# A change to a kernel

A Trainium2 kernel in raw Bass for eight cores. Each change is traced through the code before it is run; then its result is given, and at the end why.

## The inputs

From the reference program:

~~~python
kernel_name = 'mk_seq_postln_d1_jaxref_1024_66a343'
def setup_inputs(seed: int = 0):
    np.random.seed(seed)
    _w = jnp.asarray
    def _L0_attn_setup():
        import jax, jax.numpy as jnp
        import numpy as np
        B, N, D, H, BS = (4, 4096, 1024, 16, 64)
        key = jax.random.key(seed)
        ks = jax.random.split(key, 5)
        s = 0.02
        w = lambda k: jax.random.normal(k, (D, D), dtype=jnp.float32) * s
        return {'x': jax.random.normal(ks[0], (B, N, D), dtype=jnp.float32), 'Wq': w(ks[1]), 'bq': jnp.zeros((D,), jnp.float32), 'Wk': w(ks[2]), 'bk': jnp.zeros((D,), jnp.float32), 'Wv': w(ks[3]), 'bv': jnp.zeros((D,), jnp.float32), 'Wo': w(ks[4]), 'bo': jnp.zeros((D,), jnp.float32), 'global_indices': jnp.array([0, N // BS - 1], dtype=jnp.int32)}
    _L0_attn_in = _L0_attn_setup()
    def _L0_ffn_setup():
        import jax, jax.numpy as jnp
        import numpy as np
        B, S, D, H, E, K = (4, 2048, 1024, 4096, 4, 2)
        key = jax.random.key(seed)
        ks = jax.random.split(key, 7)
        s1 = 1.0 / np.sqrt(D)
        s2 = 1.0 / np.sqrt(H)
        return {'x': jax.random.normal(ks[0], (B, S, D), jnp.float32), 'w1': jax.random.uniform(ks[1], (E, D, H), jnp.float32, -s1, s1), 'b1': jax.random.uniform(ks[2], (E, H), jnp.float32, -s1, s1), 'w2': jax.random.uniform(ks[3], (E, H, D), jnp.float32, -s2, s2), 'b2': jax.random.uniform(ks[4], (E, D), jnp.float32, -s2, s2), 'wr': jax.random.uniform(ks[5], (D, E), jnp.float32, -s1, s1), 'br': jax.random.uniform(ks[6], (E,), jnp.float32, -s1, s1)}
    _L0_ffn_in = _L0_ffn_setup()
    _d = {
        "L0_attn_x": _L0_attn_in["x"],
        "L0_attn_Wq": _L0_attn_in["Wq"],
        "L0_attn_bq": _L0_attn_in["bq"],
        "L0_attn_Wk": _L0_attn_in["Wk"],
        "L0_attn_bk": _L0_attn_in["bk"],
        "L0_attn_Wv": _L0_attn_in["Wv"],
        "L0_attn_bv": _L0_attn_in["bv"],
        "L0_attn_Wo": _L0_attn_in["Wo"],
        "L0_attn_bo": _L0_attn_in["bo"],
        "L0_attn_global_indices": _L0_attn_in["global_indices"],
        "L0_ffn_w1": _L0_ffn_in["w1"],
        "L0_ffn_b1": _L0_ffn_in["b1"],
        "L0_ffn_w2": _L0_ffn_in["w2"],
        "L0_ffn_b2": _L0_ffn_in["b2"],
        "L0_ffn_wr": _L0_ffn_in["wr"],
        "L0_ffn_br": _L0_ffn_in["br"],
    }
    _x0 = _d["L0_attn_x"]
    _d["L0_attn_x"] = jax.random.normal(jax.random.fold_in(jax.random.key(seed), 1), (16, 2048, 1024), dtype=_x0.dtype)
    del _x0
    return _d
~~~

## The kernel

This version passes the check below. Parts that the changes do not touch are left out, as marked.

~~~python
from contextlib import ExitStack
import numpy as np
import concourse.bass as bass
import concourse.mybir as mybir
from concourse.bass_utils import run_bass_kernel_spmd
F32 = mybir.dt.float32
BF16 = mybir.dt.bfloat16
U32 = mybir.dt.uint32
AF = mybir.ActivationFunctionType
ALU = mybir.AluOpType
AX = mybir.AxisListType
N_CORES = 8
B_CORE = 2
SEQ = 2048
D = 1024
NH = 16
DH = 64
BS = 64
NB = SEQ // BS
E = 4
HID = 4096
TOK = B_CORE * SEQ
NPR = 8
NCH = SEQ // 128
NBLK = TOK // 128
TILE = 512
NFULL, NHALF = 14, 7
ORDER = ("F",) * NFULL + ("H",) * NHALF
NT = len(ORDER)
NQ = [4 if o == "F" else 2 for o in ORDER]
QC = [sum(NQ[:j]) for j in range(NT + 1)]
CS_HC = (1, 3, 4, 6, 7)
CAP = TOK
VT = 40
GROUPS = ((0, 8), (8, 8), (16, 8), (24, 6), (30, 2))
XLD = [(kind, NCH * b + c) for b in range(B_CORE) for kind in "wo" for c in range(NCH)]
XIDX = {key: i for i, key in enumerate(XLD)}
TRASH = 512
SEMS = (
    "const", "vi", "cst_ld", "bo_ld", "bvb_ld", "wv_ld", "wo_ld", "wqk_ld0", "wqk_ld1",
    "xt_ld0", "xt_ld1", "xt_ld2", "xt_ld3", "bq8", "init_st", "wrb_ld", "rp_ld", "won_ld", "sm3", "wo_ps", "wow", "xws", "lg_ps", "lg_rd",
    "pp_ps0", "pp_ps1", "pp_ev0", "pp_ev1", "vg_cp", "g_cp", "gq_cp",
    "s_ps", "mx", "exp", "t_ps", "pt_ev", "pv_ps", "rz", "nrm", "ctx",
    "rmx", "rrz",
    "ct_ps", "ct_ev", "o_ps", "r_add", "bst", "agg", "lnv", "rstd", "nmr", "x1",
    "xr_ld0", "xr_ld1", "xr_ld2", "bo_s", "bo3", "cvt", "acc_st0", "acc_st1", "acc_st2", "xs_st0", "xs_st1",
# ... lines 47 to 55 left out
def build_program(g_gather, g_keep):
    NK = len(g_keep)
    nc = bass.Bass("TRN2", target_bir_lowering=False)
    def hbm(name, shape, dt, kind="Internal"):
        return nc.dram_tensor(name, shape, dt, kind=kind).ap()
    IN = "ExternalInput"
# ... lines 62 to 87 left out
    S = {n: es.enter_context(nc.semaphore(n)) for n in SEMS}
    def sb(es_, name, shape, dtype):
        return es_.enter_context(nc.sbuf_tensor(name, shape, dtype))
    def psum(name, shape, dtype):
        return es.enter_context(nc.psum_tensor(name, shape, dtype))
    ident = sb(es, "ident", [128, 128], BF16)
# ... lines 94 to 123 left out
    es_a = ExitStack()
    wv = sb(es_a, "wv_sb", [128, 8 * D], BF16)
    wqk = [sb(es_a, f"wqk_sb{i}", [128, 2 * D], BF16) for i in range(2)]
    xT = sb(es_a, "xT_sb", [128, 8 * SEQ], BF16)
    kT = [sb(es_a, f"kT{i}", [128, SEQ], BF16) for i in range(2)]
    V = sb(es_a, "V", [128, NCH * NH * 65], BF16)
    qT = [sb(es_a, f"qT{i}", [128, SEQ], BF16) for i in range(2)]
    wo = sb(es_a, "wo_sb", [128, 8 * D], BF16)
    ctx = sb(es_a, "ctx", [128, NCH * D], BF16)
    kTg = [sb(es_a, f"kTg{i}", [128, 128], BF16) for i in range(2)]
    qTg = [sb(es_a, f"qTg{i}", [128, 128], BF16) for i in range(2)]
    vg = sb(es_a, "vg", [128, NH * 65], BF16)
    bv_b = sb(es_a, "bv_b", [128, D], BF16)
    bo3 = sb(es_a, "bo3", [128, D], BF16)
    bqk = sb(es_a, "bqk_sb", [128, 16], F32)
    bq8 = sb(es_a, "bq8", [128, 8], F32)
    nmx = [sb(es_a, f"nmx{i}", [128, 4], F32) for i in range(3)]
    rzt = sb(es_a, "rzt", [128, 4], F32)
    rmx4 = sb(es_a, "rmx4", [128, 4], F32)
    rnmx = sb(es_a, "rnmx", [128, 2], F32)
    rrzt = sb(es_a, "rrzt", [128, 1], F32)
    ctxT = [sb(es_a, f"ctxT{i}", [128, D], BF16) for i in range(2)]
    xr = [sb(es_a, f"xr{i}", [128, D], F32) for i in range(3)]
    xb16 = [sb(es_a, f"xb16_{i}", [128, D], BF16) for i in range(2)]
    junk = sb(es_a, "junk", [128, D], BF16)
    with ExitStack() as e1:
        P = [sb(e1, f"P{i}", [128, 640], BF16) for i in range(3)]
        PT = [sb(e1, f"PT{i}", [128, 640], BF16) for i in range(2)]
        P_row = sb(e1, "P_row", [128, SEQ], BF16)
        PT_row = sb(e1, "PT_row", [128, SEQ], BF16)
        ntmp = [sb(e1, f"ntmp{i}", [128, 256], F32) for i in range(2)]
    es_a.close()
    wr_b = wv.bitcast(F32)
    won = ctx[:, 8 * D:16 * D]
# ... lines 158 to 187 left out
    psP = [psum("psP0", [128, 512], F32), psum("psP1", [128, 512], F32)]
    psPb = [t.bitcast(BF16) for t in psP]
    psS = psum("psS", [128, 2048], F32)
    psT = psum("psT", [128, 1024], BF16)
    psV = psum("psV", [128, 512], F32)
    gateF = tab.bitcast(F32)
    ddF = dd.bitcast(F32)
    NPAIRS = NPR * B_CORE
    RANKS_AT = {}
    for g, (k0, nb) in enumerate(GROUPS):
        RANKS_AT.setdefault(min(k0 + nb, k0 - k0 % NCH + NCH - 1), []).append(g)
    def n_acc(i):
        return sum(1 for j in range(i % 3, i + 1, 3) if XLD[j][0] == "o")
    def next_rows(j, hf, q):
        n2 = NQ[j + 1] if j + 1 < NT else 0
        at = NQ[j] * hf + q
        return [q2 for q2 in range(n2) if max(0, 2 * NQ[j] - 1 - n2 + q2) == at]
    R1_STEP = {3: 0, 4: 1, 5: 2, 6: 3}
    R2_STEP = {7: 0, 8: 1, 9: 2, 10: 3}
    RT_STEP = {12: 0, 13: 1}
    RV_STEP = 15
    POS = {}
    nbank = [0, 0]
    def put(key, bank):
        POS[key] = (bank, nbank[bank])
        nbank[bank] += 1
    def kq_in_pair(n):
        return (n + 1) % NPR != 0
    def kq_part(n, c):
        m, s = (n + 1, c - 2) if c >= 2 else (n, c + 14)
        if m % NPR == 0 or m >= NPAIRS:
            return None
        return m, (s // 2) % 4, s // 8, s % 2
    def put_kq(n):
        for tt in range(4):
            put(("k", n, tt), 0)
            put(("q", n, tt), 1)
    def put_v(b):
        for c in range(NCH):
            put(("v", b, c, 0), 0)
            put(("v", b, c, 1), 1)
# ... lines 229 to 255 left out
    def kq_col(t, which, dc):
        return wqk[t % 2][:, 1024 * which + 128 * dc:1024 * which + 128 * dc + 128]
    def vcol(c, h):
        return V[:, (NH * c + h) * 65:(NH * c + h) * 65 + 65]
    glob = set(g_keep)
    def plain_parts(c):
        keep = [g for g in (2 * c, 2 * c + 1) if g not in glob]
        if len(keep) == 2:
            return 0, 128
        if len(keep) == 0:
            return None
        return (0, 64) if keep[0] % 2 == 0 else (64, 128)
# ... lines 268 to 283 left out
        def load_x(i):
            if i >= 3:
                kind, k = XLD[i - 3]
                if kind == "w":
                    sp.wait_ge(S["xws"], E * (k + 1))
                else:
                    sp.wait_ge(S[f"acc_st{i % 3}"], 32 * n_acc(i - 3))
            k = XLD[i][1]
            sp.dma_start(xr[i % 3][:, :], x_h[128 * k:128 * k + 128, :]).then_inc(S[f"xr_ld{i % 3}"], 16)
# ... lines 293 to 344 left out
    def run_gpsimd(gp):
        def load_wqk(n):
            if n >= 2:
                for w in range(2):
                    bank, m = POS[("kq"[w], n - 2, 3)]
                    gp.wait_ge(S[f"pp_ps{bank}"], m + 1)
            gp.dma_start(wqk[n % 2][:, :], wqk_h[n % NPR]).then_inc(S[f"wqk_ld{n % 2}"], 16)
        def load_xT(b):
            for t in range(4):
                gp.dma_start(xT[:, 4096 * t:4096 * t + 4096], xT_h[b][t]).then_inc(S[f"xt_ld{t}"], 16)
        load_wqk(0)
        load_xT(0)
        gp.dma_start(wv[:, :], wv_h).then_inc(S["wv_ld"], 16)
        gp.dma_start(bv_b[:, :], bv_h.partition_broadcast(128)).then_inc(S["bvb_ld"], 16)
        gp.memset(ones_bf[:, :], 1.0)
        gp.memset(ones32[:, :], 1.0)
        gp.memset(ident[:, :], 0.0)
        gp.memset(epsc[:, :], 1e-5)
        gp.memset(mcar[:, :], 0.0)
        gp.memset(mcar_bf[:, :], 0.0)
        for e in range(E):
            gp.memset(wts4[:, e:e + 1], float(E - e))
            gp.memset(ebase[:, e:e + 1], float(CAP * e))
        gp.memset(V[:, :].rearrange("p (c k) -> p c k", k=65)[:, :, 64:65], 1.0)
# ... lines 369 to 379 left out
        gp.memset(bo3[:, :], 0.0)
        gp.memset(vinit, 0).then_inc(S["vi"], 1)
        gp.wait_ge(S["vi"], 1)
        gp.iota(vinit.rearrange("p (t q w) -> p t q w", q=4, w=2)[:, :, :, 0], [[0, VT], [128, 4]],
                base=TOK, channel_multiplier=1).then_inc(S["vi"], 1)
        gp.affine_select(out=ident[:, :], in_=ident[:, :], compare_op=ALU.not_equal, fill=1.0,
                         base=0, pattern=[[-1, 128]], channel_multiplier=1)
        gp.affine_select(out=ltri[:, :], in_=ones_bf[:, :], compare_op=ALU.is_gt, fill=0.0,
                         base=0, pattern=[[1, 128]], channel_multiplier=-1).then_inc(S["const"], 1)
        jobs = [(w, s, k, e) for e in range(E) for k in range(8)
                for w, s in ((w1_h, w1s), (w2_h, w2s))]
        def cast(i):
            src, dst, k, e = jobs[i]
            gp.dma_start(dst[k][128 * e:128 * e + 128, :],
                         src[k][128 * e:128 * e + 128, :]).then_inc(S["cast0" if e == 0 else "castr"], 16)
        load_wqk(1)
        gp.dma_start(won, won_h).then_inc(S["won_ld"], 16)
        gp.dma_start(wo[:, :], wo_h).then_inc(S["wo_ld"], 16)
        for b in range(B_CORE):
            for pr in range(NPR):
# ... lines 400 to 403 left out
                if pr == NPR - 1 and b + 1 < B_CORE:
# ... lines 405 to 407 left out
                    gp.wait_ge(S["xws"], E * NCH * (b + 1))
                    gp.dma_start(wv[:, :], wv_h).then_inc(S["wv_ld"], 16)
                for i in range(4):
                    cast(4 * n + i)
# ... lines 412 to 418 left out
        def load_tab(j):
            gp.indirect_dma_start(tab[:, 2 * QC[j]:2 * QC[j + 1]], None, vt8 if NQ[j] == 4 else vt4,
                                  bass.IndirectOffsetOnAxis(ap=vidx[:, j:j + 1], axis=0)).then_inc(S["tab_ld"], 16)
        def load_rows(j):
            gp.wait_ge(S["tab_ld"], 16 * (j + 1))
            if j:
                gp.wait_ge(S["ft_ps"], QC[j])
            for q in range(NQ[j]):
                t = 2 * (QC[j] + q)
                gp.indirect_dma_start(xg[:, D * q:D * q + D], None, xs,
                                      bass.IndirectOffsetOnAxis(ap=tab[:, t:t + 1], axis=0)
                                      ).then_inc(S["xg_ld"], 16)
        def load_b1(j):
            if j:
                gp.wait_ge(S["h_act"], 32 * (j - 1) + 1)
            gp.indirect_dma_start(b1g[j % 2][:, :], None, b1_h,
                                  bass.IndirectOffsetOnAxis(ap=widx[:, j:j + 1], axis=0)).then_inc(S["b1_ld"], 16)
        def load_w(dst, srcs, sem, k, j):
            gp.indirect_dma_start(dst[:, 4096 * k:4096 * k + 4096], None, srcs[k],
                                  bass.IndirectOffsetOnAxis(ap=wnew[:, j:j + 1], axis=0),
                                  bounds_check=last_w, oob_is_err=False).then_inc(S[f"{sem}{k}"], 16)
# ... lines 440 to 489 left out
    def run_tensor(pe):
        pe.wait_ge(S["const"], 1)
        def claim(key):
            bank, m = POS[key]
            if m:
                pe.wait_ge(S[f"pp_ev{bank}"], m)
            return bank
        def kq_half(n, tt, which, half):
# ... lines 498 to 507 left out
            if half:
                mm.then_inc(S[f"pp_ps{bank}"], 1)
        def kq_tile(n, tt, which):
            kq_half(n, tt, which, 0)
            kq_half(n, tt, which, 1)
        def v_tile(b, c, half):
            bank = claim(("v", b, c, half))
            if c == 0 and half == 0:
                pe.wait_ge(S["wv_ld"], 16 * (b + 1))
            for dc in range(8):
                o = 4096 * (c // 4) + 512 * dc + 128 * (c % 4)
                mm = pe.matmul(psP[bank][:, :], xT[:, o:o + 128],
                               wv[:, D * dc + 512 * half:D * dc + 512 * half + 512], start=dc == 0, stop=dc == 7)
            mm.then_inc(S[f"pp_ps{bank}"], 1)
        def scores(n, c):
            G = 16 * n + c
            if c == 0:
                bank, m = POS[("k", n, 3)]
                pe.wait_ge(S[f"pp_ev{bank}"], m + 1)
                pe.wait_ge(S["g_cp"], n + 1)
            if c % 4 == 0:
                bank, m = POS[("q", n, c // 4)]
                pe.wait_ge(S[f"pp_ev{bank}"], m + 1)
            if c == 0:
                if n == NPR:
                    pe.wait_ge(S["r_add"], 2 * NCH)
            if G >= 2:
                pe.wait_ge(S["exp"], G - 1)
            lo, hi = (64 * (2 * c - 1)) % SEQ, (64 * (2 * c + 2)) % SEQ
            for u in range(2):
                o = 1024 * (G % 2) + 512 * u
                pe.matmul(psS[:, o + 64:o + 192], qT[n % 2][64 * u:64 * u + 64, 128 * c:128 * c + 128],
                          kT[n % 2][64 * u:64 * u + 64, 128 * c:128 * c + 128], start=True, stop=False)
            for u in range(2):
                o = 1024 * (G % 2) + 512 * u
                pe.matmul(psS[0:64, o:o + 64], qT[n % 2][64 * u:64 * u + 64, 128 * c:128 * c + 64],
                          kT[n % 2][64 * u:64 * u + 64, lo:lo + 64], start=False, stop=False)
                pe.matmul(psS[64:128, o:o + 64], qT[n % 2][64 * u:64 * u + 64, 128 * c + 64:128 * c + 128],
                          kT[n % 2][64 * u:64 * u + 64, hi:hi + 64], start=False, stop=False)
            for u in range(2):
                o = 1024 * (G % 2) + 512 * u
                mm = pe.matmul(psS[:, o + 192:o + 320], qT[n % 2][64 * u:64 * u + 64, 128 * c:128 * c + 128],
                               kTg[n % 2][64 * u:64 * u + 64, :], start=False, stop=True)
            mm.then_inc(S["s_ps"], 1)
        def turn(n, c):
            G = 16 * n + c
            pe.wait_ge(S["exp"], G + 1)
            if G:
                pe.wait_ge(S["pt_ev"], G)
            if c == 0 and n == NPR:
                pe.wait_ge(S["ct_ev"], NCH)
            for u in range(2):
                p = P[G % 3][:, 320 * u:320 * u + 320]
                o = 320 * u
                pe.matmul(psT[:, o:o + 128], p[:, 64:192], ident[:, :], start=True, stop=True, is_transpose=True)
                pe.matmul(psT[64:128, o + 128:o + 192], p[0:64, 0:64], ident[0:64, 0:64], start=True, stop=True,
                          is_transpose=True)
                pe.matmul(psT[0:64, o + 128:o + 192], p[64:128, 0:64], ident[64:128, 64:128], start=True, stop=True,
                          is_transpose=True)
                mm = pe.matmul(psT[:, o + 192:o + 320], p[:, 192:320], ident[:, :], start=True, stop=True,
                               is_transpose=True)
            mm.then_inc(S["t_ps"], 1)
        def values(n, c):
            G = 16 * n + c
            pe.wait_ge(S["pt_ev"], G + 1)
            if G:
                pe.wait_ge(S["nrm"], G)
            if c == 0:
                pe.wait_ge(S["vg_cp"], n // NPR + 1)
                if n == NPR:
                    pe.wait_ge(S["rt_i"], 2)
                    pe.wait_ge(S["lg_rd"], NCH)
            for u in range(2):
                h = 2 * (n % NPR) + u
                t = PT[G % 2][:, 320 * u:320 * u + 320]
                o = 130 * u
                cl, ch = (c - 1) % NCH, (c + 1) % NCH
                pe.matmul(psV[:, o:o + 65], t[:, 0:128], vcol(c, h), start=u == 0, stop=False)
                pe.matmul(psV[64:128, o:o + 65], t[0:64, 128:192], vcol(ch, h)[0:64, :], start=False, stop=False)
                pe.matmul(psV[0:64, o:o + 65], t[64:128, 128:192], vcol(cl, h)[64:128, :], start=False, stop=False)
                mm = pe.matmul(psV[:, o + 65:o + 130], t[:, 192:320], vg[:, 65 * h:65 * h + 65], start=False,
                               stop=u == 1)
            mm.then_inc(S["pv_ps"], 1)
        def row_scores(n, i, j, again):
            bank = claim((("r1", "r2")[again], n, i, j))
            if again == 0 and j == 0 and i == 0:
                pe.wait_ge(S["gq_cp"], n + 1)
            for u in range(2):
                mm = pe.matmul(psP[bank][64 * u:64 * u + 64, :], qTg[n % 2][64 * u:64 * u + 64, 64 * i:64 * i + 64],
                               kT[n % 2][64 * u:64 * u + 64, 512 * j:512 * j + 512], start=True, stop=True)
            mm.then_inc(S[f"pp_ps{bank}"], 1)
        def row_turn(n, i, half):
            bank = claim(("rt", n, i, half))
            for j in (2 * half, 2 * half + 1):
                bank2, m2 = POS[("r2", n, i, j)]
                pe.wait_ge(S[f"pp_ev{bank2}"], m2 + 1)
            for j in range(8):
                ci = 8 * half + j
                mm = pe.matmul(psPb[bank][:, 128 * j:128 * j + 128], P_row[:, 128 * ci:128 * ci + 128],
                               ident[:, :], start=True, stop=True, is_transpose=True)
            mm.then_inc(S[f"pp_ps{bank}"], 1)
        def row_values(n, i):
            bank = claim(("rv", n, i))
            for half in range(2):
                bank2, m2 = POS[("rt", n, i, half)]
                pe.wait_ge(S[f"pp_ev{bank2}"], m2 + 1)
            for u in range(2):
                for ci in range(16):
                    mm = pe.matmul(psP[bank][64 * u:64 * u + 64, 0:65],
                                   PT_row[:, 128 * ci + 64 * u:128 * ci + 64 * u + 64],
                                   vcol(ci, 2 * (n % NPR) + u), start=ci == 0, stop=ci == 15)
            mm.then_inc(S[f"pp_ps{bank}"], 1)
        def ctx_turn(k):
            b, c = k // NCH, k % NCH
            if c == 0:
                pe.wait_ge(S["ctx"], 128 * (b + 1))
                pe.wait_ge(S["pt_ev"], 128 * (b + 1))
                if NK:
                    bank, m = POS[("rv", NPR * b + NPR - 1, NK - 1)]
# ... lines 627 to 629 left out
            for f in range(8):
                mm = pe.matmul(psT[:, 128 * f:128 * f + 128], ctx[:, D * c + 128 * f:D * c + 128 * f + 128],
                               ident[:, :], start=True, stop=True, is_transpose=True)
            mm.then_inc(S["ct_ps"], 1)
        def out_proj(k):
            c = k % NCH
# ... lines 636 to 676 left out
        for tt in range(4):
# ... lines 678 to 742 left out
        def rows_turn(j, q):
            pe.wait_ge(S["xg_ld"], 16 * QC[j + 1])
            if QC[j] + q:
                pe.wait_ge(S["ft_ev"], QC[j] + q)
            else:
                pe.wait_ge(S["ct_ev"], NBLK)
            for dc in range(8):
                mm = pe.matmul(psT[:, 128 * dc:128 * dc + 128], xg[:, D * q + 128 * dc:D * q + 128 * dc + 128],
                               ident[:, :], start=True, stop=True, is_transpose=True)
            mm.then_inc(S["ft_ps"], 1)
        for q in range(NQ[0]):
            rows_turn(0, q)
        for j in range(NT):
# ... lines 756 to 759 left out
            for hc in range(32):
# ... lines 761 to 765 left out
                for dc in range(8):
                    o = 4096 * (hc // 4) + 512 * dc + 128 * (hc % 4)
                    mm = pe.matmul(psS[:, 512 * (m % 4):512 * (m % 4) + w], w1sb[:, o:o + 128],
                                   xTf[:, TILE * dc:TILE * dc + w], start=dc == 0, stop=dc == 7)
                mm.then_inc(S["h_ps"], 1)
            for hf in range(2):
                for q in range(NQ[j]):
# ... lines 773 to 775 left out
                    for hc in range(32):
# ... lines 777 to 780 left out
                        mm = pe.matmul(psP[s % 2][:, :], hT[:, TILE * hc + 128 * q:TILE * hc + 128 * q + 128],
                                       w2sb[:, 16384 * hf + 512 * hc:16384 * hf + 512 * hc + 512],
                                       start=hc == 0, stop=hc == 31)
                    mm.then_inc(S["y_ps"], 1)
                    for q2 in next_rows(j, hf, q):
                        rows_turn(j + 1, q2)
# ... lines 787 to 789 left out
        for half in range(2):
            pe.matmul(psS[:, 512 * half:512 * half + 512], ones32[:, :], cacc[:, 512 * half:512 * half + 512],
                      start=True, stop=False)
            pe.matmul(psS[:, 512 * half:512 * half + 512], ones32[0:E, :], b2sb[0:E, 512 * half:512 * half + 512],
                      start=False, stop=True).then_inc(S["cs_ps"], 1)
    def run_scalar(ac):
        def q_evac(n, tt):
            bank, m = POS[("q", n, tt)]
            ac.wait_ge(S[f"pp_ps{bank}"], m + 1)
            if n == 0 and tt == 0:
                ac.wait_ge(S["bq8"], 1)
            ac.activation(qT[n % 2][:, 512 * tt:512 * tt + 512], psP[bank][:, :], AF.Identity,
                          bias=bq8[:, n % NPR:n % NPR + 1], scale=0.125).then_inc(S[f"pp_ev{bank}"], 1)
        def soft(n, c):
            G = 16 * n + c
            ac.wait_ge(S["mx"], G + 1)
            if G >= 3:
                ac.wait_ge(S["t_ps"], G - 2)
            for u in range(2):
                o = 1024 * (G % 2) + 512 * u
                ac.activation(P[G % 3][:, 320 * u:320 * u + 192], psS[:, o:o + 192], AF.Exp,
                              bias=nmx[G % 3][:, u:u + 1])
                a = ac.activation(P[G % 3][:, 320 * u + 192:320 * u + 320], psS[:, o + 192:o + 320], AF.Exp,
                                  bias=nmx[G % 3][:, 2 + u:3 + u])
            a.then_inc(S["exp"], 1)
        def turned(n, c):
            G = 16 * n + c
            ac.wait_ge(S["t_ps"], G + 1)
            if G >= 2:
                ac.wait_ge(S["pv_ps"], G - 1)
            ac.activation(PT[G % 2][:, :], psT[:, 0:640], AF.Copy).then_inc(S["pt_ev"], 1)
        def row_soft(n, i, j):
            R = NK * n + i
            if j == 0:
                ac.wait_ge(S["rmx"], R + 1)
                if R:
                    before = (n, i - 1) if i else (n - 1, NK - 1)
                    for half in range(2):
                        bank, m = POS[("rt", *before, half)]
                        ac.wait_ge(S[f"pp_ps{bank}"], m + 1)
            bank, m = POS[("r2", n, i, j)]
            ac.wait_ge(S[f"pp_ps{bank}"], m + 1)
            ac.activation(P_row[:, 512 * j:512 * j + 512], psP[bank][:, :], AF.Exp,
                          bias=rnmx[:, R % 2:R % 2 + 1]).then_inc(S[f"pp_ev{bank}"], 1)
        ac.wait_ge(S["cst_ld"], 32)
        for tt in range(4):
            q_evac(0, tt)
        for b in range(B_CORE):
# ... lines 838 to 856 left out
            def ctx_turned(k):
                ac.wait_ge(S["ct_ps"], k + 1)
                if k >= 2:
                    ac.wait_ge(S["o_ps"], 2 * (k - 1))
                ac.activation(ctxT[k % 2][:, :], psT[:, :], AF.Copy).then_inc(S["ct_ev"], 1)
            ctx_turned(NCH * b)
            for c in range(NCH):
# ... lines 864 to 881 left out
                for g in RANKS_AT.get(k, ()):
                    ac.wait_ge(S["rt_d"], g + 1)
                    ac.activation(rts[5][:, 0:GROUPS[g][1]], rts[4][:, 0:GROUPS[g][1]], AF.Exp).then_inc(S["rt_e"], 1)
        ac.wait_ge(S["b1a_ld"], 16)
        ac.activation(gb1a[:, :], b1a[:, :], AF.Gelu).then_inc(S["gb1a"], 1)
        for j in range(NT):
# ... lines 888 to 892 left out
            for hc in range(32):
# ... lines 894 to 897 left out
                ac.activation(hT[:, TILE * hc:TILE * hc + w], psS[:, 512 * (m % 4):512 * (m % 4) + w], AF.Gelu,
                              bias=b1g[j % 2][:, hc:hc + 1]).then_inc(S["h_act"], 1)
        for half in range(2):
            ac.wait_ge(S["cs_ps"], half + 1)
            ac.activation(csum[:, 512 * half:512 * half + 512], psS[:, 512 * half:512 * half + 512],
                          AF.Copy).then_inc(S["cs_ev"], 1)
        for k in range(NBLK):
            i = k % 2
            ac.wait_ge(S["t_agg"], k + 1)
            ac.activation(mv[i][:, 2:3], mv[i][:, 1:2], AF.Ln, bias=epsc[:, :]).then_inc(S["t_ln"], 1)
            ac.wait_ge(S["t_ln"], k + 1)
            ac.activation(mv[i][:, 2:3], mv[i][:, 2:3], AF.Exp, scale=-0.5).then_inc(S["t_rs"], 1)
            ac.wait_ge(S["t_nm"], k + 1)
            ac.activation(tb[k][:, :], tb[k][:, :], AF.Identity, bias=mv[i][:, 3:4],
                          scale=mv[i][:, 2:3]).then_inc(S["t_y"], 1)
    def run_vector(v):
        n_rt = 0
        def k_evac(n, tt):
            bank, m = POS[("k", n, tt)]
            v.wait_ge(S[f"pp_ps{bank}"], m + 1)
            v.tensor_scalar(kT[n % 2][:, 512 * tt:512 * tt + 512], psP[bank][:, :],
                            bqk[:, 8 + n % NPR:9 + n % NPR], None, ALU.add).then_inc(S[f"pp_ev{bank}"], 1)
        def gq_copies(n):
            bank, m = POS[("q", n, 3)]
            v.wait_ge(S[f"pp_ev{bank}"], m + 1)
            for i, g in enumerate(g_keep):
                cp = v.tensor_copy(qTg[n % 2][:, 64 * i:64 * i + 64], qT[n % 2][:, 64 * g:64 * g + 64])
            cp.then_inc(S["gq_cp"], 1)
        def g_copies(n):
            bank, m = POS[("k", n, 3)]
            v.wait_ge(S[f"pp_ev{bank}"], m + 1)
            for i, g in enumerate(g_gather):
                cp = v.tensor_copy(kTg[n % 2][:, 64 * i:64 * i + 64], kT[n % 2][:, 64 * g:64 * g + 64])
            cp.then_inc(S["g_cp"], 1)
        def v_evac(b, c):
            for half in range(2):
                bank, m = POS[("v", b, c, half)]
                v.wait_ge(S[f"pp_ps{bank}"], m + 1)
                v.tensor_tensor(
                    V[:, 65 * (NH * c + 8 * half):65 * (NH * c + 8 * half + 8)].rearrange(
                        "p (h k) -> p h k", k=65)[:, :, 0:64],
                    psP[bank][:, :].rearrange("p (h k) -> p h k", k=64),
                    bv_b[:, 512 * half:512 * half + 512].rearrange("p (h k) -> p h k", k=64),
                    ALU.add).then_inc(S[f"pp_ev{bank}"], 1)
        def vg_copies(b):
            for half in range(2):
                bank, m = POS[("v", b, NCH - 1, half)]
                v.wait_ge(S[f"pp_ev{bank}"], m + 1)
            for i, g in enumerate(g_gather):
                cp = v.tensor_copy(vg[64 * i:64 * i + 64, :],
                                   V[64 * (g % 2):64 * (g % 2) + 64, 65 * NH * (g // 2):65 * NH * (g // 2 + 1)])
            cp.then_inc(S["vg_cp"], 1)
        def maxes(n, c):
            G = 16 * n + c
            v.wait_ge(S["s_ps"], G + 1)
            if G >= 3:
                v.wait_ge(S["exp"], G - 2)
            s3 = psS[:, 1024 * (G % 2):1024 * (G % 2) + 1024].rearrange("p (u k) -> p u k", k=512)
            v.reduce_max(nmx[G % 3][:, 0:2], s3[:, :, 0:192], AX.X, negate=True)
            v.reduce_max(nmx[G % 3][:, 2:4], s3[:, :, 192:320], AX.X, negate=True).then_inc(S["mx"], 1)
        def normal(n, c):
            G = 16 * n + c
            v.wait_ge(S["pv_ps"], G + 1)
            o4 = psV[:, 0:260].rearrange("p (k w) -> p k w", w=65)
            if G:
                v.wait_ge(S["nrm"], G)
            v.reciprocal(rzt[:, :].unsqueeze(2), o4[:, :, 64:65]).then_inc(S["rz"], 1)
            v.wait_ge(S["rz"], G + 1)
            if G >= 2:
                v.wait_ge(S["ctx"], G - 1)
            v.tensor_tensor(ntmp[G % 2][:, :].rearrange("p (k w) -> p k w", w=64), o4[:, :, 0:64],
                            rzt[:, :].unsqueeze(2).broadcast_to([128, 4, 64]), ALU.mult).then_inc(S["nrm"], 1)
            v.wait_ge(S["nrm"], G + 1)
            parts = plain_parts(c)
            pr = n % NPR
            if c == 0 and n == NPR:
                v.wait_ge(S["ct_ps"], NCH)
            if parts is None:
                v.memset(dum[:, :], 0.0).then_inc(S["ctx"], 1)
            else:
                lo, hi = parts
                t4 = ntmp[G % 2][lo:hi, :].rearrange("p (u s w) -> p u s w", s=2, w=64)
                v.tensor_tensor(ctx[lo:hi, D * c + 128 * pr:D * c + 128 * pr + 128].rearrange(
                    "p (u w) -> p u w", w=64), t4[:, :, 0, :], t4[:, :, 1, :], ALU.add).then_inc(S["ctx"], 1)
        def row_max(n, i, j):
            R = NK * n + i
            bank, m = POS[("r1", n, i, j)]
            v.wait_ge(S[f"pp_ps{bank}"], m + 1)
            v.reduce_max(rmx4[:, j:j + 1], psP[bank][:, :], AX.X).then_inc(S[f"pp_ev{bank}"], 1)
            if j == 3:
                v.wait_ge(S[f"pp_ev{bank}"], m + 1)
                if R >= 2:
                    before = divmod(R - 2, NK)
                    for j2 in (2, 3):
                        bank2, m2 = POS[("r2", *before, j2)]
                        v.wait_ge(S[f"pp_ev{bank2}"], m2 + 1)
                v.reduce_max(rnmx[:, R % 2:R % 2 + 1], rmx4[:, :], AX.X, negate=True).then_inc(S["rmx"], 1)
        def row_turned(n, i, half):
            R = NK * n + i
            bank, m = POS[("rt", n, i, half)]
            v.wait_ge(S[f"pp_ps{bank}"], m + 1)
            if R:
                before = (n, i - 1) if i else (n - 1, NK - 1)
                bank2, m2 = POS[("rv", *before)]
                v.wait_ge(S[f"pp_ps{bank2}"], m2 + 1)
            v.tensor_copy(PT_row[:, 1024 * half:1024 * half + 1024], psPb[bank][:, :]).then_inc(S[f"pp_ev{bank}"], 1)
        def row_normal(n, i):
            R, g = NK * n + i, g_keep[i]
            bank, m = POS[("rv", n, i)]
            v.wait_ge(S[f"pp_ps{bank}"], m + 1)
            v.reciprocal(rrzt[:, :], psP[bank][:, 64:65]).then_inc(S["rrz"], 1)
            v.wait_ge(S["rrz"], R + 1)
            for u in range(2):
                o = D * (g // 2) + 128 * (n % NPR) + 64 * u
                cp = v.tensor_scalar(ctx[64 * (g % 2):64 * (g % 2) + 64, o:o + 64],
                                     psP[bank][64 * u:64 * u + 64, 0:64], rrzt[64 * u:64 * u + 64, :], None, ALU.mult)
            cp.then_inc(S[f"pp_ev{bank}"], 1)
        def x_router(b, m):
            k, e = NCH * b + m // E, m % E
            i = XIDX["w", k]
            v.wait_ge(S[f"xr_ld{i % 3}"], 16 * (i // 3 + 1))
            if m == 0:
                v.wait_ge(S["wrb_ld"], 16 * (b + 1))
            if k == 0 and e == 0:
                v.wait_ge(S["init_st"], 64)
            else:
                v.wait_ge(S["xws"], E * k + e)
            v.scalar_tensor_tensor(junk[:, :], xr[i % 3][:, :], 1.0, wr_b[:, D * e:D * e + D], ALU.mult,
                                   ALU.mult, accum_out=xw[:, E * k + e:E * k + e + 1]).then_inc(S["xws"], 1)
        def in_three(parts, x, rest):
            for i in range(3):
                step(v.tensor_copy(parts[i], rest if i else x))
                if i < 2:
                    step(v.tensor_tensor(rest, rest if i else x, parts[i], ALU.subtract))
        def router_small():
            v.wait_ge(S["rp_ld"], 32)
            step(v.tensor_copy(sm[:, 0:32], wrp))
            w3 = wrp.rearrange("p (c e) -> p e c", e=E)
            step(v.reduce_sum(sm[:, 32:36], w3, AX.X))
            b3 = smr[:, 0:32].rearrange("p (e c) -> p e c", c=8)
            step(v.tensor_tensor(b3, w3, bop.unsqueeze(1).broadcast_to([128, E, 8]), ALU.mult))
            step(v.reduce_sum(sm[:, 36:40], b3, AX.X))
            in_three([sm3[:, 40 * i:40 * i + 40] for i in range(3)], sm, smr)
            v.memset(dum[:, :], 0.0).then_inc(S["sm3"], 1)
        def router_out():
            v.wait_ge(S["wo_ps"], 1)
            step(v.reduce_sum(wof.rearrange("p (c e) -> p c e", e=E),
                              psV[:, 320:416].rearrange("p (c s e) -> p c e s", s=3, e=E), AX.X))
            step(v.reduce_sum(wb[:, :], psV[:, 416:440].rearrange("p (s k) -> p k s", s=3), AX.X))
            w4 = wow[:, :].rearrange("p (c s e) -> p s c e", s=3, e=E)
            in_three([w4[:, i] for i in range(3)], wof.rearrange("p (c e) -> p c e", e=E),
                     wor.rearrange("p (c e) -> p c e", e=E))
            v.memset(dum[:, :], 0.0).then_inc(S["wow"], 1)
        def step(op):
            nonlocal n_rt
            op.then_inc(S["rt"], 1)
            n_rt += 1
            v.wait_ge(S["rt"], n_rt)
# ... lines 1056 to 1063 left out
            def be(t):
                return t[:, 0:E * nb].rearrange("p (b e) -> p b e", e=E)
            def wide(t):
                return t[:, 0:nb].unsqueeze(2).broadcast_to([128, nb, E])
            def each(t):
                return t[:, 0:E].unsqueeze(1).broadcast_to([128, nb, E])
# ... lines 1070 to 1094 left out
            def be(t):
                return t[:, 0:E * nb].rearrange("p (b e) -> p b e", e=E)
# ... lines 1097 to 1120 left out
        v.tensor_scalar(bq8[:, :], bqk[:, 0:8], 0.125, None, ALU.mult).then_inc(S["bq8"], 1)
        for tt in range(4):
# ... lines 1123 to 1235 left out
        EJ, WI = rtt[1][:, 0:NT], rtt[2][:, 0:NT]
# ... lines 1237 to 1242 left out
        WN = rtt[3][:, 0:NT]
# ... lines 1244 to 1253 left out
        def rows_turned(j, q):
            v.wait_ge(S["ft_ps"], QC[j] + q + 1)
            if q == 0 and j:
                v.wait_ge(S["h_ps"], 32 * j)
            v.tensor_copy(xTf[:, :].rearrange("p (c t) -> p c t", t=TILE)[:, :, 128 * q:128 * q + 128],
                          psT[:, :].rearrange("p (c t) -> p c t", t=128)).then_inc(S["ft_ev"], 1)
# ... lines 1260 to 1304 left out
        def shift(k):
            i = k % 2
            v.wait_ge(S["t_rs"], k + 1)
            v.wait_ge(S["t_agg"], k + 1)
            v.scalar_tensor_tensor(mv[i][:, 3:4], mv[i][:, 0:1], -1.0, mv[i][:, 2:3], ALU.mult,
                                   ALU.mult).then_inc(S["t_nm"], 1)
# ... lines 1311 to 1334 left out
def _gi_semantics(gi, nb):
    gi = [int(v) for v in np.asarray(gi).tolist()]
    wrapped = [v + nb if v < 0 else v for v in gi]
    g_gather = [min(max(v, 0), nb - 1) for v in wrapped]
    g_keep = sorted({v for v in wrapped if 0 <= v < nb})
    return g_gather, g_keep
def kernel(L0_attn_x, L0_attn_Wq, L0_attn_bq, L0_attn_Wk, L0_attn_bk,
# ... lines 1342 to 1345 left out
    B = x.shape[0]
    g_gather, g_keep = _gi_semantics(L0_attn_global_indices, NB)
    nc = build_program(g_gather, g_keep)
    def f32(a):
        return np.ascontiguousarray(a, dtype=np.float32)
    def by_part(w):
        w = f32(w).T.reshape(8, 128, D)
        return f32(w.transpose(1, 0, 2))
# ... lines 1354 to 1371 left out
        "w2": f32(w2.reshape(8, E * 128, 4096)),
        "b2": f32(L0_ffn_b2),
    }
    in_maps = []
    for c in range(N_CORES):
        shard = x[B_CORE * c:B_CORE * (c + 1)]
        xT = f32(shard.transpose(0, 2, 1).reshape(B_CORE, 8, 128, 4, 512).transpose(0, 3, 2, 1, 4)
                 .reshape(B_CORE, 4, 128, 4096))
        in_maps.append(dict(common, x=f32(shard.reshape(TOK, D)), xT=xT))
    res = run_bass_kernel_spmd(nc, in_maps, core_ids=list(range(N_CORES)))
    out = np.concatenate([np.asarray(r["y"]).reshape(B_CORE, SEQ, D)
                          for r in res.results], axis=0)
    return out.astype(np.float32)
~~~

## The check

Each version is built for the chip and then run in the instruction-level simulator with its race detector on. The run must end, and the outputs must be finite and agree with the reference within bounds. A version can fail by a data race, a semaphore race, a deadlock, NaN or inf, wrong values, a read of memory that it has not written, or a refusal by the build. The simulator fills memory that was never written with NaN and refuses most reads of bytes that still belong to an earlier tile. The race detector takes semaphore waits and drains, with what follows from them, as order. Queue order serves between TensorE's matmuls and transposes, except in the row-tile case below; on another engine it does not order a compute instruction's write after an earlier compute instruction's read, whatever the distance. It also counts as data races, when nothing orders them, two engines on one PSUM bank and 32-partition quadrant, reads included; two matmuls from different row tiles of one tiling mode into one bank and quadrant; and two Pool instructions in which different Q7 cores both read or both write the same 16 partitions, the cores being counted from each operand's start partition. A wait on an engine's compute instruction covers its earlier compute instructions. Most reads of SBUF or PSUM bytes last written under another tensor's name are refused, padding included.

## Change 1, to the kernel above

~~~diff
--- before.py
+++ after.py
@@ -137,6 +137,8 @@
     bo3 = sb(es_a, "bo3", [128, D], BF16)
     bqk = sb(es_a, "bqk_sb", [128, 16], F32)
     bq8 = sb(es_a, "bq8", [128, 8], F32)
+    mq = sb(es_a, "mq", [2, 128], BF16)
+    mk = sb(es_a, "mk", [2, 256], BF16)
     nmx = [sb(es_a, f"nmx{i}", [128, 4], F32) for i in range(3)]
     rzt = sb(es_a, "rzt", [128, 4], F32)
     rmx4 = sb(es_a, "rmx4", [128, 4], F32)
@@ -147,8 +149,8 @@
     xb16 = [sb(es_a, f"xb16_{i}", [128, D], BF16) for i in range(2)]
     junk = sb(es_a, "junk", [128, D], BF16)
     with ExitStack() as e1:
-        P = [sb(e1, f"P{i}", [128, 640], BF16) for i in range(3)]
-        PT = [sb(e1, f"PT{i}", [128, 640], BF16) for i in range(2)]
+        P = [sb(e1, f"P{i}", [128, 768], BF16) for i in range(3)]
+        PT = [sb(e1, f"PT{i}", [128, 768], BF16) for i in range(2)]
         P_row = sb(e1, "P_row", [128, SEQ], BF16)
         PT_row = sb(e1, "PT_row", [128, SEQ], BF16)
         ntmp = [sb(e1, f"ntmp{i}", [128, 256], F32) for i in range(2)]
@@ -359,6 +361,8 @@
         gp.memset(ones_bf[:, :], 1.0)
         gp.memset(ones32[:, :], 1.0)
         gp.memset(ident[:, :], 0.0)
+        gp.memset(mq[:, :], 1.0)
+        gp.memset(mk[:, :], -1e30)
         gp.memset(epsc[:, :], 1e-5)
         gp.memset(mcar[:, :], 0.0)
         gp.memset(mcar_bf[:, :], 0.0)
@@ -384,6 +388,14 @@
                 base=TOK, channel_multiplier=1).then_inc(S["vi"], 1)
         gp.affine_select(out=ident[:, :], in_=ident[:, :], compare_op=ALU.not_equal, fill=1.0,
                          base=0, pattern=[[-1, 128]], channel_multiplier=1)
+        gp.affine_select(out=mq[:, :], in_=mq[:, :], compare_op=ALU.is_gt, fill=0.0,
+                         base=1, pattern=[[1, 128]], channel_multiplier=-64)
+        gp.affine_select(out=mq[:, :], in_=mq[:, :], compare_op=ALU.is_gt, fill=0.0,
+                         base=64, pattern=[[-1, 128]], channel_multiplier=64)
+        gp.affine_select(out=mk[:, :], in_=mk[:, :], compare_op=ALU.is_gt, fill=0.0,
+                         base=-191, pattern=[[1, 256]], channel_multiplier=192)
+        gp.affine_select(out=mk[:, :], in_=mk[:, :], compare_op=ALU.is_gt, fill=0.0,
+                         base=256, pattern=[[-1, 256]], channel_multiplier=-192)
         gp.affine_select(out=ltri[:, :], in_=ones_bf[:, :], compare_op=ALU.is_gt, fill=0.0,
                          base=0, pattern=[[1, 128]], channel_multiplier=-1).then_inc(S["const"], 1)
         jobs = [(w, s, k, e) for e in range(E) for k in range(8)
@@ -525,29 +537,28 @@
                 bank, m = POS[("k", n, 3)]
                 pe.wait_ge(S[f"pp_ev{bank}"], m + 1)
                 pe.wait_ge(S["g_cp"], n + 1)
-            if c % 4 == 0:
-                bank, m = POS[("q", n, c // 4)]
+            if c == 0 or c in (3, 7, 11):
+                bank, m = POS[("q", n, (c + 1) // 4)]
                 pe.wait_ge(S[f"pp_ev{bank}"], m + 1)
             if c == 0:
                 if n == NPR:
                     pe.wait_ge(S["r_add"], 2 * NCH)
             if G >= 2:
                 pe.wait_ge(S["exp"], G - 1)
-            lo, hi = (64 * (2 * c - 1)) % SEQ, (64 * (2 * c + 2)) % SEQ
+            lo = 128 * c
+            parts = ((0, lo, 256),) if c < NCH - 1 else ((0, lo, 128), (128, 0, 128))
+            for i, (at, k0, w) in enumerate(parts):
+                for u in range(2):
+                    o = 1024 * (G % 2) + 512 * u + at
+                    pe.matmul(psS[:, o:o + w], qT[n % 2][64 * u:64 * u + 64, 128 * c:128 * c + 128],
+                              kT[n % 2][64 * u:64 * u + 64, k0:k0 + w], start=i == 0, stop=False)
             for u in range(2):
                 o = 1024 * (G % 2) + 512 * u
-                pe.matmul(psS[:, o + 64:o + 192], qT[n % 2][64 * u:64 * u + 64, 128 * c:128 * c + 128],
-                          kT[n % 2][64 * u:64 * u + 64, 128 * c:128 * c + 128], start=True, stop=False)
+                pe.matmul(psS[:, o + 256:o + 384], qT[n % 2][64 * u:64 * u + 64, 128 * c:128 * c + 128],
+                          kTg[n % 2][64 * u:64 * u + 64, :], start=False, stop=False)
             for u in range(2):
                 o = 1024 * (G % 2) + 512 * u
-                pe.matmul(psS[0:64, o:o + 64], qT[n % 2][64 * u:64 * u + 64, 128 * c:128 * c + 64],
-                          kT[n % 2][64 * u:64 * u + 64, lo:lo + 64], start=False, stop=False)
-                pe.matmul(psS[64:128, o:o + 64], qT[n % 2][64 * u:64 * u + 64, 128 * c + 64:128 * c + 128],
-                          kT[n % 2][64 * u:64 * u + 64, hi:hi + 64], start=False, stop=False)
-            for u in range(2):
-                o = 1024 * (G % 2) + 512 * u
-                mm = pe.matmul(psS[:, o + 192:o + 320], qT[n % 2][64 * u:64 * u + 64, 128 * c:128 * c + 128],
-                               kTg[n % 2][64 * u:64 * u + 64, :], start=False, stop=True)
+                mm = pe.matmul(psS[:, o:o + 256], mq[:, :], mk[:, :], start=False, stop=True)
             mm.then_inc(S["s_ps"], 1)
         def turn(n, c):
             G = 16 * n + c
@@ -557,15 +568,10 @@
             if c == 0 and n == NPR:
                 pe.wait_ge(S["ct_ev"], NCH)
             for u in range(2):
-                p = P[G % 3][:, 320 * u:320 * u + 320]
-                o = 320 * u
-                pe.matmul(psT[:, o:o + 128], p[:, 64:192], ident[:, :], start=True, stop=True, is_transpose=True)
-                pe.matmul(psT[64:128, o + 128:o + 192], p[0:64, 0:64], ident[0:64, 0:64], start=True, stop=True,
-                          is_transpose=True)
-                pe.matmul(psT[0:64, o + 128:o + 192], p[64:128, 0:64], ident[64:128, 64:128], start=True, stop=True,
-                          is_transpose=True)
-                mm = pe.matmul(psT[:, o + 192:o + 320], p[:, 192:320], ident[:, :], start=True, stop=True,
-                               is_transpose=True)
+                for i in range(3):
+                    o = 384 * u + 128 * i
+                    mm = pe.matmul(psT[:, o:o + 128], P[G % 3][:, o:o + 128], ident[:, :], start=True, stop=True,
+                                   is_transpose=True)
             mm.then_inc(S["t_ps"], 1)
         def values(n, c):
             G = 16 * n + c
@@ -579,13 +585,11 @@
                     pe.wait_ge(S["lg_rd"], NCH)
             for u in range(2):
                 h = 2 * (n % NPR) + u
-                t = PT[G % 2][:, 320 * u:320 * u + 320]
+                t = PT[G % 2][:, 384 * u:384 * u + 384]
                 o = 130 * u
-                cl, ch = (c - 1) % NCH, (c + 1) % NCH
                 pe.matmul(psV[:, o:o + 65], t[:, 0:128], vcol(c, h), start=u == 0, stop=False)
-                pe.matmul(psV[64:128, o:o + 65], t[0:64, 128:192], vcol(ch, h)[0:64, :], start=False, stop=False)
-                pe.matmul(psV[0:64, o:o + 65], t[64:128, 128:192], vcol(cl, h)[64:128, :], start=False, stop=False)
-                mm = pe.matmul(psV[:, o + 65:o + 130], t[:, 192:320], vg[:, 65 * h:65 * h + 65], start=False,
+                pe.matmul(psV[:, o:o + 65], t[:, 128:256], vcol((c + 1) % NCH, h), start=False, stop=False)
+                mm = pe.matmul(psV[:, o + 65:o + 130], t[:, 256:384], vg[:, 65 * h:65 * h + 65], start=False,
                                stop=u == 1)
             mm.then_inc(S["pv_ps"], 1)
         def row_scores(n, i, j, again):
@@ -798,7 +802,11 @@
             ac.wait_ge(S[f"pp_ps{bank}"], m + 1)
             if n == 0 and tt == 0:
                 ac.wait_ge(S["bq8"], 1)
-            ac.activation(qT[n % 2][:, 512 * tt:512 * tt + 512], psP[bank][:, :], AF.Identity,
+            cut = 0 if tt else 64
+            if tt == 0:
+                ac.activation(qT[n % 2][:, SEQ - 64:SEQ], psP[bank][:, 0:64], AF.Identity,
+                              bias=bq8[:, n % NPR:n % NPR + 1], scale=0.125)
+            ac.activation(qT[n % 2][:, 512 * tt + cut - 64:512 * tt + 448], psP[bank][:, cut:512], AF.Identity,
                           bias=bq8[:, n % NPR:n % NPR + 1], scale=0.125).then_inc(S[f"pp_ev{bank}"], 1)
         def soft(n, c):
             G = 16 * n + c
@@ -807,9 +815,9 @@
                 ac.wait_ge(S["t_ps"], G - 2)
             for u in range(2):
                 o = 1024 * (G % 2) + 512 * u
-                ac.activation(P[G % 3][:, 320 * u:320 * u + 192], psS[:, o:o + 192], AF.Exp,
+                ac.activation(P[G % 3][:, 384 * u:384 * u + 256], psS[:, o:o + 256], AF.Exp,
                               bias=nmx[G % 3][:, u:u + 1])
-                a = ac.activation(P[G % 3][:, 320 * u + 192:320 * u + 320], psS[:, o + 192:o + 320], AF.Exp,
+                a = ac.activation(P[G % 3][:, 384 * u + 256:384 * u + 384], psS[:, o + 256:o + 384], AF.Exp,
                                   bias=nmx[G % 3][:, 2 + u:3 + u])
             a.then_inc(S["exp"], 1)
         def turned(n, c):
@@ -817,7 +825,7 @@
             ac.wait_ge(S["t_ps"], G + 1)
             if G >= 2:
                 ac.wait_ge(S["pv_ps"], G - 1)
-            ac.activation(PT[G % 2][:, :], psT[:, 0:640], AF.Copy).then_inc(S["pt_ev"], 1)
+            ac.activation(PT[G % 2][:, :], psT[:, 0:768], AF.Copy).then_inc(S["pt_ev"], 1)
         def row_soft(n, i, j):
             R = NK * n + i
             if j == 0:
@@ -927,7 +935,8 @@
             bank, m = POS[("k", n, 3)]
             v.wait_ge(S[f"pp_ev{bank}"], m + 1)
             for i, g in enumerate(g_gather):
-                cp = v.tensor_copy(kTg[n % 2][:, 64 * i:64 * i + 64], kT[n % 2][:, 64 * g:64 * g + 64])
+                r = (g + 1) % NB
+                cp = v.tensor_copy(kTg[n % 2][:, 64 * i:64 * i + 64], kT[n % 2][:, 64 * r:64 * r + 64])
             cp.then_inc(S["g_cp"], 1)
         def v_evac(b, c):
             for half in range(2):
@@ -944,8 +953,9 @@
                 bank, m = POS[("v", b, NCH - 1, half)]
                 v.wait_ge(S[f"pp_ev{bank}"], m + 1)
             for i, g in enumerate(g_gather):
+                r = (g + 1) % NB
                 cp = v.tensor_copy(vg[64 * i:64 * i + 64, :],
-                                   V[64 * (g % 2):64 * (g % 2) + 64, 65 * NH * (g // 2):65 * NH * (g // 2 + 1)])
+                                   V[64 * (r % 2):64 * (r % 2) + 64, 65 * NH * (r // 2):65 * NH * (r // 2 + 1)])
             cp.then_inc(S["vg_cp"], 1)
         def maxes(n, c):
             G = 16 * n + c
@@ -953,8 +963,8 @@
             if G >= 3:
                 v.wait_ge(S["exp"], G - 2)
             s3 = psS[:, 1024 * (G % 2):1024 * (G % 2) + 1024].rearrange("p (u k) -> p u k", k=512)
-            v.reduce_max(nmx[G % 3][:, 0:2], s3[:, :, 0:192], AX.X, negate=True)
-            v.reduce_max(nmx[G % 3][:, 2:4], s3[:, :, 192:320], AX.X, negate=True).then_inc(S["mx"], 1)
+            v.reduce_max(nmx[G % 3][:, 0:2], s3[:, :, 0:256], AX.X, negate=True)
+            v.reduce_max(nmx[G % 3][:, 2:4], s3[:, :, 256:384], AX.X, negate=True).then_inc(S["mx"], 1)
         def normal(n, c):
             G = 16 * n + c
             v.wait_ge(S["pv_ps"], G + 1)
@@ -1375,7 +1385,7 @@
     in_maps = []
     for c in range(N_CORES):
         shard = x[B_CORE * c:B_CORE * (c + 1)]
-        xT = f32(shard.transpose(0, 2, 1).reshape(B_CORE, 8, 128, 4, 512).transpose(0, 3, 2, 1, 4)
+        xT = f32(np.roll(shard, 64, axis=1).transpose(0, 2, 1).reshape(B_CORE, 8, 128, 4, 512).transpose(0, 3, 2, 1, 4)
                  .reshape(B_CORE, 4, 128, 4096))
         in_maps.append(dict(common, x=f32(shard.reshape(TOK, D)), xT=xT))
     res = run_bass_kernel_spmd(nc, in_maps, core_ids=list(range(N_CORES)))
~~~

### Trace

1. The diff, hunk by hunk.
 - New SBUF tensors `mq` [2,128] and `mk` [2,256], BF16.
 - `P` (3) and `PT` (2) grow from 640 to 768 columns.
 - Pool memsets `mq` to 1.0 and `mk` to -1e30.
 - Pool runs two in-place `affine_select`s on `mq` and two on `mk`, before the `ltri` one that increments `const`.
 - `scores`: q waits move to c = 0, 3, 7, 11; one 256-wide key window; global columns at 256:384; a K=2 mask matmul. It touches `psS` banks 2(G%2)+u.
 - `turn`: six 128x128 transposes into `psT` 0:768.
 - `values`: two window matmuls and one global matmul per u into `psV`.
 - `q_evac`: destination shifted by -64, with an extra activation for tt = 0.
 - `soft`, `turned`, `maxes`: widths 256/384/768.
 - `g_copies`, `vg_copies`: source block r = (g+1)%32.
 - Host: `xT` rolled by 64 tokens.

2. Is the roll consistent? Position p holds token p-64, so `kT` column 128c is token 128c-64. For c = 0 the columns 0:256 are tokens -64..191, which are blocks 31, 0, 1, 2. For c = 7 the columns 896:1152 are blocks 13..16. For c = 15 `parts` takes 1920:2048 (blocks 29, 30; tokens 1856..1983) and then 0:128 (blocks 31, 0). That is the wrapped window 2c-1..2c+2 each time. `vcol(c)` and `vcol((c+1)%16)` hold the same positions.

3. Row attention sums over all 2048 positions, with `P_row` and `V` both in rolled order, so the sum is the same. The router and the residual take `x_h`, which is not rolled. Global indices are [0, 63]; the clamp gives g_gather = [0, 31] and g_keep = [0]. The sources become r = 1 and r = 0, which are tokens 0..63 and 1984..2047. Both are right.

4. `q_evac`: tt = 0 sends bank columns 0:64 to `qT` 1984:2048 and 64:512 to 0:448; tt = 1 goes to 448:960; tt = 3 to 1472:1984. So `qT` is in token order. Chunk 3 (384..511) needs tt = 1 and waits for `(3+1)//4` = 1; chunk 7 waits for 2; chunk 11 waits for 3; chunk 15 needs tt = 3 and 0. The increment sits on the second activation and covers the first.

5. Can the earlier waits deadlock? `kq_part` makes q tile 3 of pair n at c = 0, 1 of pair n (s = 14, 15), and tiles 0..2 in the preceding pair. The wait at c = 11 comes long after. Pair 0 has all four `q_evac` calls first on Scalar. No cycle shows in the printed lines.

6. Mask values. `mq`: the first select keeps 1+y-64p > 0, so row 1 keeps y >= 64; the second keeps 64-y+64p > 0, so row 0 keeps y < 64. `mk`: -191+y+192p > 0 leaves row 0 with y >= 192; 256-y-192p > 0 leaves row 1 with y < 64. The product puts -1e30 on queries 0..63 for columns 192..255 and on queries 64..127 for columns 0..63. Those are the two blocks outside each half's window. The exponent is finite and gives 0, so no NaN arises.

7. Accumulation. The first `start=True` clears the whole bank's bits, as the Trainium skill's PSUM page states. At c = 15 the second part finds clear bits and overwrites; the global columns do too; the mask finds set bits and adds. Ends at 384 <= 512 floats stay in one bank. `psT` 768 BF16 columns are 1536 bytes of a 2 KiB bank.

8. Row tiles: bank u = 1 takes K=64 matmuls from row 64 and then a K=2 matmul from row 0. Is that a forbidden pair? K=2 occupies a 32-row strip, another tiling mode than the 64-row one, so the clause "of one tiling mode" does not cover it. The kept `ones32` then `ones32[0:E, :]` pair also mixes modes in a bank. For u = 0 and u = 1 the K=64 tiles go to different banks.

9. `vg_copies` reads partitions 64..127 of `V` into 0..63 with one tensor input, after waits on the last V evacuations, which cover chunk 0. The ones columns come from Pool before `const`, which PE waits for.

10. Space: five tensors grow by 256 bytes and `mq`, `mk` add 768, about 2 KiB per partition. The total, and where later tensors overlay these, are in left-out lines.

11. Who orders the Pool writes of `mq`? The memsets stand before `gp.memset(vinit, 0).then_inc(S["vi"], 1)` and `gp.wait_ge(S["vi"], 1)`. That wait covers the earlier Pool instructions, so memset to first select is closed, for `ident` and for `mq`, `mk` alike.

12. Next is the first `mq` select against the second. `gp.affine_select(out=mq[:, :], in_=mq[:, :], ... base=1 ...)` is followed directly by `gp.affine_select(out=mq[:, :], in_=mq[:, :], ... base=64 ...)`. Neither carries an increment and no wait stands between. The first reads and writes `mq`; the second reads what the first wrote and writes over what the first read. Does queue order serve? The check gives it only to TensorE; on another engine it does not order a write after an earlier read. Both use partitions 0..1, one Q7 core, so the skill's stale-read warning across cores does not apply, but the detector's rule asks for a wait or drain.

13. Does a later wait rescue it? `const` is incremented by the `ltri` select and waited on by PE, which orders all selects before the PE reads, but not the two selects between themselves. The `vi` increment on the iota is not waited on between them either. The same pair occurs on `mk`. The kept `ident` select is different: it is the only select on `ident`, and its earlier writer is a memset behind the `vi` wait.

14. Weighing. The arithmetic of the window, the mask, the roll and the q order all closes, so wrong values are unlikely. The unordered pair of in-place selects on `mq`, and again on `mk`, is fixed in the program and comes early on Pool on every schedule. Overlay placement remains unseen. The forecast is a data race reported on `mq`; the residual chance of passing is that the detector takes same-core Pool order for back-to-back selects.

Verdict before the run: it fails with a data race (chance of passing: 13 in 100).

### Result

The version failed with a data race.

~~~text
RaceCondition: Single-core race (core 0)
READ(mq) without proper synchronization with prior op WRITE(mq) which is Pool instruction #55, but this READ is only synchronized with Pool instructions through #52.
Prior Instruction I-612 :  PL TensorScalarAffineSelect out=[dt.bfloat16@mq_set:[[128, 2], [1, 128]]] in=[R[Pool_zero], dt.bfloat16@mq_set:[[128, 2], [1, 128]]] base=1 pattern=[[1, 128]] channel_multiplier=-64 compare_op=AluOpType.is_gt fill_value=nan 
Current Instruction I-613 :  PL TensorScalarAffineSelect out=[dt.bfloat16@mq_set:[[128, 2], [1, 128]]] in=[R[Pool_zero], dt.bfloat16@mq_set:[[128, 2], [1, 128]]] base=64 pattern=[[-1, 128]] channel_multiplier=64 compare_op=AluOpType.is_gt fill_value=nan 
~~~

## Trying a fix

Steps 12 and 13 found it. The WRITE(mq) is Pool #55, I-612, the select with `base=1`; the READ(mq) is I-613, the select with `base=64`, ordered only through #52. A repair has to put a wait or an explicit drain between the in-place selects, and on `mk` too, where the same pair stands.

~~~diff
--- before.py
+++ after.py
@@ -38,5 +38,5 @@
 TRASH = 512
 SEMS = (
-    "const", "vi", "cst_ld", "bo_ld", "bvb_ld", "wv_ld", "wo_ld", "wqk_ld0", "wqk_ld1",
+    "const", "vi", "msk", "cst_ld", "bo_ld", "bvb_ld", "wv_ld", "wo_ld", "wqk_ld0", "wqk_ld1",
     "xt_ld0", "xt_ld1", "xt_ld2", "xt_ld3", "bq8", "init_st", "wrb_ld", "rp_ld", "won_ld", "sm3", "wo_ps", "wow", "xws", "lg_ps", "lg_rd",
     "pp_ps0", "pp_ps1", "pp_ev0", "pp_ev1", "vg_cp", "g_cp", "gq_cp",
@@ -391,8 +391,9 @@
         gp.affine_select(out=mq[:, :], in_=mq[:, :], compare_op=ALU.is_gt, fill=0.0,
                          base=1, pattern=[[1, 128]], channel_multiplier=-64)
+        gp.affine_select(out=mk[:, :], in_=mk[:, :], compare_op=ALU.is_gt, fill=0.0,
+                         base=-191, pattern=[[1, 256]], channel_multiplier=192).then_inc(S["msk"], 1)
+        gp.wait_ge(S["msk"], 1)
         gp.affine_select(out=mq[:, :], in_=mq[:, :], compare_op=ALU.is_gt, fill=0.0,
                          base=64, pattern=[[-1, 128]], channel_multiplier=64)
-        gp.affine_select(out=mk[:, :], in_=mk[:, :], compare_op=ALU.is_gt, fill=0.0,
-                         base=-191, pattern=[[1, 256]], channel_multiplier=192)
         gp.affine_select(out=mk[:, :], in_=mk[:, :], compare_op=ALU.is_gt, fill=0.0,
                          base=256, pattern=[[-1, 256]], channel_multiplier=-192)
~~~

The first selects on `mq` and `mk` now run before one wait on `msk`, which covers both, and the second selects follow it; `const` still covers all four for TensorE. A separate semaphore leaves the counts of `vi` alone, at the price of one more of the 256 on the core, of which some are reserved. What may still show is a fault that the early race hid: an order between the grown tensors and later overlays, or the K=2 matmul beside the K=64 row tiles. The window arithmetic closes, so passing is likelier. Chance of passing: 75 in 100.

The patched version passed the check.

The run confirms that one wait on `msk` orders both pairs of selects, and that no further fault shows in the check; the patched version was not run on a chip. The patch cures the fault and keeps the whole change. No run tested the `mk` order alone; by the check's rule that pair needs a wait or an explicit drain as the `mq` pair does. No other printed place needs mending.

## Why change 1 failed

The deciding rule comes from the check: between compute instructions of one engine outside TensorE, order needs a semaphore wait or a drain. In the printed lines before the change no two selects worked in place on one buffer: `ident` had a single one, and the `vi` wait separated it from its memset.

For the chip the matter is unclear: the Trainium skill's GPSIMD page warns of stale reads when a different core wrote the partitions, but here both selects start at the same partition, so the same core handles rows 0 and 1.

The trace in hindsight. The forecast was right, and by the real cause. Step 12 decided it, with step 11 showing that the `vi` wait covers only the memsets and step 13 that `const` comes too late. The message confirms the `mq` pair; the `mk` pair was not reached, though the repair covers it too.

Recounted, the mask rows in step 6, the window columns in step 2 and the wait indices in step 4 hold. Step 8, on K=64 and K=2 tiles in one bank, was settled by reading the check's clause; the patched version keeps those matmuls and passes. Step 10 rested on left-out lines for the space; the patched version keeps those tensor sizes too. Step 5 spoke from printed lines only, and the patched version ends without a deadlock.

To carry over. When a Pool instruction reads or overwrites what an earlier Pool instruction wrote, as two in-place updates of one buffer do, check that a drain, or a semaphore wait that covers the first, stands between them. The increment may sit on the first or on a later Pool compute instruction before the second; a wait that counts only increments from before the first covers only what came earlier.
